# A change to a kernel

A Trainium2 kernel in raw Bass. Each change is traced through the code before it is run; then its result is given, and at the end why.

## The inputs

From the reference program:

~~~python
kernel_name = 'mk_decoder_preln_d1_seqx_r4_23ee3c'
~~~

The reference program's inputs, by name, type and shape:

~~~text
x: float32 [4, 512, 512]
ctx_512: float32 [4, 512, 128]
L0_attn_weight_qkv: float32 [3072, 512]
L0_attn_weight_proj: float32 [512, 2048]
L0_ffn_gate_w: float32 [8, 512]
L0_ffn_w1: float32 [8, 352, 512]
L0_ffn_w2: float32 [8, 352, 512]
L0_ffn_w3: float32 [8, 512, 352]
L0_ffn_sw1: float32 [704, 512]
L0_ffn_sw2: float32 [704, 512]
L0_ffn_sw3: float32 [512, 704]
~~~

## The kernel

This version passes the check below. Parts that the changes do not touch are left out, as marked.

~~~python
from collections import namedtuple
from contextlib import ExitStack
import concourse.bass as bass
from concourse import mybir
P = 128
ALU = mybir.AluOpType
ACT = mybir.ActivationFunctionType
AX_X = mybir.AxisListType.X
F32 = mybir.dt.float32
F32R = mybir.dt.float32r
BF16 = mybir.dt.bfloat16
BATCH, SEQ, HID = 4, 512, 512
TOK_TILES = SEQ // P
TILES = BATCH * TOK_TILES
KC = HID // P
# ... lines 16 to 20 left out
ATT_SCALE = float(D) ** -0.5
# ... lines 22 to 35 left out
class Count:
    def __init__(self, sem, start=0):
        self.sem, self.start, self.n = sem, start, 0
    def mark(self, ins):
        ins.then_inc(self.sem, 1)
        self.n += 1
        return self.start + self.n
    def seal(self, eng, ins):
        eng.wait_ge(self.sem, self.mark(ins))
# ... lines 45 to 130 left out
def turned(pe, dst, src, ident):
    return pe.matmul(dst, src, ident, start=True, stop=True, is_transpose=True)
# ... lines 133 to 138 left out
def gather_moments(eng, count, st, first, n, s_var):
# ... lines 140 to 145 left out
    eng.tensor_scalar(st["ve"][:, tiles], st["mv"][:, tiles, 1], EPS, None, ALU.add).then_inc(s_var, 1)
def roots(eng, count, st, first, n, s_pow, pow_value):
# ... lines 148 to 152 left out
    count.seal(eng, eng.tensor_scalar(nt, nt, -0.5, 1.5, ALU.mult, ALU.add))
    count.seal(eng, eng.tensor_tensor(rstd, rstd, nt, ALU.mult))
KV, XG, XD = 8, 4, 16
# ... lines 156 to 161 left out
VW = 32
# ... lines 163 to 175 left out
             (END + 1, 1): [("x", 0)], (END + 1, 3): [("x_low", 0), ("g", 0)]}
def cross_steps(m):
    ops = []
    for k in range(8):
        at = S_FIRST + S_UNITS * m + 2 * k
        units = [("s", n) for n in (at, at + 1) if n < S_UNITS * ITEMS]
        ops += units[0:1]
        if m < ITEMS:
            ops += [("st", 2 * k + 1), ("st", 2 * k)]
        ops += units[1:]
        if m == 0 and k in ITEM_OUTS:
            ops.append(("out", ITEM_OUTS[k]))
        ops += [("t",) + turn for turn in turns_in(m, k)]
        if 1 <= m <= ITEMS and k % 2:
            ops.append(("pv", k // 2))
        ops += [("f",) + op for op in EARLY_FFN.get((m, k), [])]
        ops.append(("end", k))
    return ops
X_TURNS = FIRST_TURNS + [op[1:] for item in range(ITEMS + 2) for op in cross_steps(item) if op[0] == "t"]
def taken(kind, n):
    return sum(what != "o" for what, _ in X_TURNS[:X_TURNS.index((kind, n)) + 1])
def score_of(u):
    return u // 8 * 2 + u % 2, u % 8 // 2
def block_of(n):
    return n // 8 * 2 + n % 2, n // 2 % TOK_TILES, n ^ 1
# ... lines 201 to 206 stand in the diff
ROWS_PAD = N_PAIR * PAIR
KINDS = EXPERTS + 1
PARTS = 3 * KINDS
TOP = 2
N_ROUTED = (TOP * BATCH * SEQ - EXPERTS) // P + EXPERTS
N_SMALL = EXPERTS + 1
N_BIG = (N_ROUTED - N_SMALL) // 2
assert 2 * N_BIG + N_SMALL == N_ROUTED
N_SLOT = N_BIG + N_SMALL
BIG = 2 * P
SORTED = N_ROUTED * P
THRESHOLDS = BATCH * SEQ // BIG
WC = 3
ROWS_LAST = WIDE - 2 * P
TAIL_TILES = 5
HEAD_TILES = TILES - TAIL_TILES
N_Y = HEAD_TILES + N_ROUTED + TAIL_TILES
RING = 3
Y_RING = 4
SMALL_AT = [(2 * i + 1) * N_SLOT // (2 * N_SMALL) for i in range(N_SMALL)]
BIG_AT = [s for s in range(N_SLOT) if s not in SMALL_AT]
COLUMN = {s: n for n, s in enumerate(BIG_AT + SMALL_AT)}
Step = namedtuple("Step", "x load y opens closes")
def ffn_steps():
    steps = [Step(t, n, t, n == 0, n == 1) for n in range(2) for t in range(2)]
# ... lines 232 to 258 left out
def logits_in(i):
    return range(*LOGITS_FROM[i:i + 2]) if i + 1 < len(LOGITS_FROM) else range(0)
# ... lines 261 to 263 left out
for step_n in range(N_FFN):
    TURNS += [("x", x) for x in turns_of(step_n)] + [("g", t) for t in logits_in(step_n)]
LAST_LOGITS = max(i for i in range(N_FFN) if len(logits_in(i)))
PICK_STEP = LAST_LOGITS + 1
RANK_STEP = PICK_STEP + 2
def mixed_tile(n):
    return n // 4 * 2 + n % 2, n // 2 % 2
def mixed_before(i):
    plan = {4: 4, 5: 8, 6: 13, 7: 18, 8: 23, 9: 28}
    return plan.get(i - TAIL_AT, 0) if i < N_FFN else TOP * TILES
def build(nc, x, ctx_in, w_qkv_t, w_proj_t, gate_t, w1_t, w2_t, w3_t, kinds, out):
    x_v = x.rearrange("b (t p) c -> b p t c", p=P)
    ctx_v = ctx_in.rearrange("b (t p) c -> b p t c", p=P)
    w1_v = w1_t.rearrange("(c p) n -> p c n", p=P)
    w2_v = w2_t.rearrange("(c p) n -> p c n", p=P)
    gate_v = gate_t.rearrange("(c p) e -> p c e", p=P)
    out_v = out.rearrange("b (t p) c -> b p t c", p=P)
    w_v = w_qkv_t.rearrange("(c p) (g n) -> g p c n", p=P, g=GROUPS)
    wo_v = w_proj_t.rearrange("(g h p) n -> g p h n", p=P, g=GROUPS)
    with ExitStack() as whole:
        def sem(name):
            return whole.enter_context(nc.semaphore(name))
        def keep(name, shape, dt=F32):
            return whole.enter_context(nc.sbuf_tensor(name, shape, dt))
        ps = whole.enter_context(nc.psum_tensor("ps", [P, 8, 512], F32))
        res = keep("res", [P, TILES, HID])
        ident = keep("ident", [P, P])
        norm = {n: keep(n, [P, TILES] + w) for n, w in (("stats", [6]), ("mv", [2]), ("ve", []), ("rstd", []),
# ... lines 292 to 297 stand in the diff
        s_dve = sem("s_dve")
        s_var = sem("s_var")
        s_pow = sem("s_pow")
        s_xn = sem("s_xn")
        s_xt = sem("s_xt")
        s_xh = sem("s_xh")
        s_xl = sem("s_xl")
        s_out = sem("s_out")
        s_wp = [sem(f"s_wp{n}") for n in range(NPROJ)]
        s_wo = sem("s_wo")
        s_wh = sem("s_wh")
        s_wl = sem("s_wl")
        s_s = sem("s_s")
        s_max = sem("s_max")
        s_exp = sem("s_exp")
        s_pn = sem("s_pn")
        s_t = sem("s_t")
        s_te = sem("s_te")
        s_pv = sem("s_pv")
        s_ah = sem("s_ah")
        s_al = sem("s_al")
        s_g = sem("s_g")
        s_q = sem("s_q")
        s_ql = sem("s_ql")
        s_tl = sem("s_tl")
        s_res = sem("s_res")
        S_BANK, T_BANK, O_BANK, G_BANK = 0, 2, 4, 6
# ... lines 325 to 335 left out
        s_xkl = sem("s_xkl")
        s_xks = sem("s_xks")
        s_xk3 = [sem(f"s_xk3{n}") for n in range(2)]
        s_xqh = sem("s_xqh")
        s_xql = sem("s_xql")
        s_xqs = sem("s_xqs")
        s_xq3 = [sem(f"s_xq3{n}") for n in range(4)]
        s_xmax = sem("s_xmax")
        s_mh = sem("s_mh")
        s_ml = sem("s_ml")
        s_ms = sem("s_ms")
        s_m3 = [sem(f"s_m3{n}") for n in range(2)]
        s_vx = sem("s_vx")
        s_od = sem("s_od")
        s_to = sem("s_to")
        s_xs = sem("s_xs")
        s_st = sem("s_st")
        s_xe = sem("s_xe")
        s_xpv = sem("s_xpv")
        s_oe = sem("s_oe")
        s_gw = sem("s_gw")
        s_fn = sem("s_fn")
        s_gt = sem("s_gt")
        s_gh = sem("s_gh")
        s_ft = sem("s_ft")
# ... lines 361 to 366 stand in the diff
        s_blank = sem("s_blank")
        s_num = sem("s_num")
        s_pick = sem("s_pick")
        s_rank = sem("s_rank")
        s_place = sem("s_place")
        s_tab = sem("s_tab")
        s_sort = sem("s_sort")
        s_xr = [sem(f"s_xr{n}") for n in range(4)]
        s_wd = [[sem(f"s_w{k}{n}") for n in range(RING)] for k in (1, 2, 3)]
        s_a1, s_a2, s_a3 = (sem(f"s_a{n}") for n in (1, 2, 3))
        s_b1, s_b2, s_b3 = (sem(f"s_b{n}") for n in (1, 2, 3))
        s_h1 = sem("s_h1")
        s_h2 = sem("s_h2")
        s_si = sem("s_si")
        s_hd = sem("s_hd")
        s_ht = sem("s_ht")
        s_hh = sem("s_hh")
        s_hl = sem("s_hl")
        s_y = sem("s_y")
        s_ya = sem("s_ya")
        s_yd = sem("s_yd")
        s_ys = [sem(f"s_ys{n}") for n in range(Y_RING)]
        s_back = [sem(f"s_back{n}") for n in range(8)]
        s_mix = sem("s_mix")
        H1, H2, HT, HY, TURN, LOGIT, RANK = 0, 1, 2, 6, 3, 5, 5
        XST, XS, XO, XT = 0, 3, 6, 7
# ... lines 393 to 399 left out
        xh = sba("xh", [P, KC, BATCH * SEQ], F32R)
        with ExitStack() as come:
            staged = come.enter_context(nc.sbuf_tensor("staged", [P, KC, BATCH * SEQ], F32))
        xl = sba("xl", [P, KC, BATCH * SEQ], F32R)
        wh = sba("wh", [P, KC, NPROJ * P], F32R)
        woh = sba("woh", [P, QPG, HID], F32R)
        with ExitStack() as come:
            w_raw = come.enter_context(nc.sbuf_tensor("w_raw", [P, KC, NPROJ * P], F32))
            wo_raw = come.enter_context(nc.sbuf_tensor("wo_raw", [P, QPG, HID], F32))
        wl = sba("wl", [P, KC, NPROJ * P], F32R)
# ... lines 410 to 455 left out
        def sbc(name, shape, dt=F32):
            return pc.enter_context(nc.sbuf_tensor(name, shape, dt))
        def block_of_weights(n):
            w12h, w3h = sbc(f"w12h{n}", [P, KC, 2, WIDE], F32R), sbc(f"w3h{n}", [P, WC, HID], F32R)
            with ExitStack() as come:
                w12_raw = come.enter_context(nc.sbuf_tensor(f"w12_raw{n}", [P, KC, 2, WIDE], F32))
                w3_raw = come.enter_context(nc.sbuf_tensor(f"w3_raw{n}", [P, WC, HID], F32))
            w12l, w3l = sbc(f"w12l{n}", [P, KC, 2, WIDE], F32R), sbc(f"w3l{n}", [P, WC, HID], F32R)
# ... lines 464 to 468 left out
        x_h = sbc("x_h", [P, 2, KC, P], F32R)
        x_l = sbc("x_l", [P, 2, KC, P], F32R)
        xg = sbc("xg", [P, 2, KC, P])
# ... lines 472 to 483 left out
        share = sbc("share", [P, TOP, TILES])
        pick = sbc("pick", [P, TOP, TILES, EXPERTS])
        chosen = sbc("chosen", [P, TILES, EXPERTS], BF16)
        place_f = sbc("place_f", [P, TOP, TILES])
        place = sbc("place", [P, TOP, TILES], mybir.dt.int32)
        total = sbc("total", [P, EXPERTS])
        counts_e = sbc("counts_e", [P, 2, EXPERTS])
        ends = sbc("ends", [P, 2, EXPERTS])
        begins = sbc("begins", [P, 2, EXPERTS])
        limit = sbc("limit", [P, EXPERTS])
        shift = sbc("shift", [P, EXPERTS])
        grid = sbc("grid", [P, 2, EXPERTS, EXPERTS])
        grid_s = sbc("grid_s", [P, N_SLOT, EXPERTS])
        grid_b = sbc("grid_b", [P, N_SMALL, EXPERTS])
        slot_f = sbc("slot_f", [P, N_SLOT])
        back_f = sbc("back_f", [P, N_SMALL])
        free_f = sbc("free_f", [P, N_SMALL])
        slot_i = sbc("slot_i", [P, N_SLOT], mybir.dt.int32)
        num_i = sbc("num_i", [P, N_BIG], mybir.dt.int32)
        number = sbc("number", [P, N_SLOT])
        back = sbc("back", [P, N_SMALL])
        rev = sbc("rev", [P, EXPERTS])
        full = sbc("full", [P, 2, THRESHOLDS])
        upto = sbc("upto", [P, EXPERTS, EXPERTS])
        before_t = sbc("before_t", [P, P], BF16)
# ... lines 509 to 519 stand in the diff
        k_way = nc.dram_tensor("k_way", (2, X_PART, KV, SEQ), F32).ap()
        q_way = nc.dram_tensor("q_way", (2, X_PART, 2 * XG, SEQ), F32).ap()
        m_way = nc.dram_tensor("m_way", (2, 2, 2, 2, SEQ), F32).ap()
        block = whole.enter_context(nc.Block())
        @block.sync
        def _(sp):
            for b in range(BATCH):
                sp.dma_start(res[:, b * TOK_TILES:(b + 1) * TOK_TILES, :], x_v[b]).then_inc(s_x[b], 16)
                if b == 0:
                    for n in range(NPROJ):
                        sp.dma_start(w_raw[:, :, columns(n)], w_v[0][:, :, columns(n)]).then_inc(s_wp[n], 16)
            sp.dma_start(wo_raw[:, :, :], wo_v[0]).then_inc(s_wo, 16)
            for g in range(GROUPS - 1):
                for n in range(NPROJ):
                    sp.wait_ge(s_g, chains_done(g, last_use(n)))
                    sp.dma_start(w_raw[:, :, columns(n)], w_v[g + 1][:, :, columns(n)]).then_inc(s_wp[n], 16)
                sp.wait_ge(s_g, chains_done(g + 1, TOK_TILES))
                sp.dma_start(wo_raw[:, :, :], wo_v[g + 1]).then_inc(s_wo, 16)
            sp.wait_ge(s_q, N_QKV * GROUPS)
            def context(b):
                if b:
                    sp.wait_ge(s_cp, b)
                    sp.wait_ge(s_vx, b)
                sp.dma_start(ctx_s[:, :, :], ctx_v[b]).then_inc(s_ctx, 16)
            def to_rows(way, hi, lo, s_hi, s_lo, value, s_kept):
# ... lines 545 to 603 left out
            def load_piece(which, load):
# ... lines 605 to 610 left out
                if load >= RING:
                    last = LOAD_LAST[load - RING]
                    if which < 2:
                        sp.wait_ge((s_h1, s_h2)[which], last + 1)
                    else:
                        sp.wait_ge(s_y, last + 1)
                if which < 2:
                    sp.dma_start(w12_raw[buf][:, :, which, :], (w1_v, w2_v)[which][:, :, bass.ds(block * WIDE, WIDE)])\
                        .then_inc(s_wd[which][buf], 16)
                else:
                    sp.dma_start(w3_raw[buf][:, :, :], w3_t[bass.ds(block * WIDE, WC * P), :]
                                 .rearrange("(i p) n -> p i n", p=P)).then_inc(s_wd[which][buf], 16)
# ... lines 623 to 637 left out
            for m in range(ITEMS):
# ... lines 639 to 656 left out
                if m == END - 4:
                    sp.dma_start(gate_s[:, :, :], gate_v).then_inc(s_gw, 16)
# ... lines 659 to 663 left out
            for which in range(3):
                load_piece(which, 1)
# ... lines 666 to 670 left out
            for which in range(3):
                load_piece(which, 2)
# ... lines 673 to 698 left out
        def _(pool):
            pool.memset(ident[:, :], 0.0).then_inc(s_cst, 1)
# ... lines 701 to 704 left out
            pool.affine_select(out=ident[:, :], in_=ident[:, :], compare_op=ALU.not_equal, fill=1.0, base=0,
# ... lines 706 to 746 left out
            def build_values(b):
# ... lines 748 to 752 left out
                for kv in range(KV):
                    ins = pool.tensor_tensor(vx[:, b % 2, kv, :, 0:XD], ctx_h[:, kv],
                                             one.unsqueeze(2).to_broadcast(shape), ALU.mult)
                ins.then_inc(s_vx, 1)
# ... lines 757 to 766 left out
            def add_result(n):
# ... lines 768 to 770 left out
                pool.tensor_tensor(dst, xo[:, n % 2].rearrange("p (t h) d -> p t (h d)", t=TOK_TILES), dst, ALU.add)\
# ... lines 772 to 824 left out
            pool.tensor_scalar(rev[:, :], numbers, -1.0, float(EXPERTS), ALU.mult, ALU.add).then_inc(s_num, 1)
            pool.tensor_scalar(back[:, :], number[:, 0:N_SMALL], -1.0, float(N_SMALL - 1), ALU.mult, ALU.add)\
                .then_inc(s_num, 1)
            for k in range(2):
                pool.tensor_scalar(full[:, k, :], number[:, 0:THRESHOLDS], float(BIG), float(k * P), ALU.mult, ALU.add)\
# ... lines 830 to 847 left out
        def _(pe):
            pe.wait_ge(s_cst, 6)
            def turn_tile(t):
# ... lines 851 to 853 left out
                for c in range(KC):
                    last = turned(pe, ps[:, S_BANK + t % 4, c * P:(c + 1) * P],
                                  staged[:, c, t * P:(t + 1) * P], ident[:, :])
# ... lines 857 to 859 left out
            def project(piece, b, bank, low_of=None):
                toks = slice(b * SEQ, (b + 1) * SEQ)
                parts = [(w[:, c, columns(piece)], xx[:, c, toks]) for w, xx in ((wh, xh), (wl, xh), (wh, xl))
                         for c in range(KC)]
                for n, (lhs, rhs) in enumerate(parts):
                    if low_of is not None and n == 2 * KC:
                        pe.wait_ge(s_xl, low_of)
                    ins = pe.matmul(ps[:, G_BANK + bank, :], lhs, rhs, start=(n == 0), stop=(n == len(parts) - 1))
                ins.then_inc(s_g, 1)
            def turn_v(bank):
                for t in range(TOK_TILES):
                    last = turned(pe, ps[:, T_BANK + bank, t * P:(t + 1) * P], v_t[:, t * P:(t + 1) * P], ident[:, :])
# ... lines 872 to 907 left out
            def turn_up(kind, n):
                if kind == "k":
                    pe.wait_ge(s_cp, n + 1)
                    for i in range(TOK_TILES):
                        ins = turned(pe, ps[:, XT, i * P:(i + 1) * P],
                                     ctx_p[:, i, :], ident[:, :])
                elif kind == "q":
                    pe.wait_ge(s_xn2, TOK_TILES * (n // (KV // 2) + 1))
                    at = n % (KV // 2) * P
                    for i in range(TOK_TILES):
                        ins = turned(pe, ps[:, XT, i * P:(i + 1) * P],
                                     xn[:, i, at:at + P], ident[:, :])
                else:
                    pe.wait_ge(s_ml, n + 1)
                    ins = turned(pe, ps[0:32, XT, 0:P], xm[:, n % 2].rearrange("p s l h -> p (s l h)"), ident[:, :])
                ins.then_inc({"k": s_kt, "q": s_qt, "m": s_mt}[kind], 1)
# ... lines 924 to 949 left out
            def group(g, place):
                for op, c, t, k in walk(place):
# ... lines 952 to 968 left out
                    elif op[0] == "turn":
                        pe.wait_ge(s_pn, N_UNIT * g + op[1] + 1)
                        pe.wait_ge(s_tl, turns_done(g, t) - 1)
                        for j in range(op[1] % TOK_TILES + 1):
                            ins = turned(pe, ps[:, T_BANK + (1 + t) % 2, j * P:(j + 1) * P],
                                               probs[op[1] % 4][:, j * P:(j + 1) * P], ident[:, :])
                        ins.then_inc(s_t, 1)
                    elif op[0] == "pv":
                        b, h = op[1] // QPG, op[1] % QPG
                        pe.wait_ge(s_tl, turns_done(g, t))
                        for j in reversed(range(TOK_TILES)):
                            for v, p in ((vh, pth), (vl, pth), (vh, ptl)):
                                pv = pe.matmul(ps[:, O_BANK + h % 2, j * P:], v[:, b % 2, j, :],
                                                p[:, 4 * j:3 * j + TOK_TILES, :].rearrange("p i n -> p (i n)"),
                                                start=(j == TOK_TILES - 1 and (v, p) == (vh, pth)), stop=True,
                                                skip_group_check=True)
# ... lines 985 to 999 left out
                    elif op[0] == "xt":
                        pe.wait_ge(s_xn, op[1] + 1)
                        chain_taken(g, place, c)
                        for j in range(KC):
                            ins = turned(pe, ps[:, G_BANK + c % 2, j * P:(j + 1) * P],
                                         staged[:, j, op[1] * P:(op[1] + 1) * P], ident[:, :])
                        ins.then_inc(s_g, 1)
# ... lines 1007 to 1022 left out
            def cross(m):
                for op in cross_steps(m):
                    if op[0] == "t":
# ... lines 1026 to 1033 left out
                        else:
                            pe.wait_ge(s_oe, n + 1)
                            for i in range(TOK_TILES):
                                ins = turned(pe, ps[:, XT, i * P:(i + 1) * P], o_t[:, n % 2, i * P:(i + 1) * P],
                                             ident[:, :])
                            ins.then_inc(s_ot, 1)
# ... lines 1040 to 1060 left out
                    elif op[0] == "pv":
# ... lines 1062 to 1069 left out
                        for h in range(XG):
                            ins = pe.matmul(ps[VW * h:VW * (h + 1), XO, :], vx[:, n // KV % 2, n % KV, j, :],
                                            xp[n % 2][:, h, j, :], start=(j == 0), stop=(j == TOK_TILES - 1),
                                            tile_position=(0, VW * h))
                        if j == TOK_TILES - 1:
                            ins.then_inc(s_xpv, 1)
            def bank_of_turn(kind, n):
                at = TURNS.index((kind, n))
                if at == 0:
                    pe.wait_ge(s_xmax, S_UNITS * ITEMS)
                if at >= 2:
                    before, m = TURNS[at - 2]
                    pe.wait_ge(s_gh if before == "g" else s_fl, m + 1)
                return TURN + at % 2
            def turn_row(bank, src):
                for c in range(KC):
                    ins = turned(pe, ps[:, bank, c * P:(c + 1) * P], src[:, c * P:(c + 1) * P], ident[:, :])
                return ins
            def turn_for_logits(t):
                pe.wait_ge(s_fn, t + 1)
                turn_row(bank_of_turn("g", t), fn_all[:, t, :]).then_inc(s_gt, 1)
            def turn_x(n):
                bank = bank_of_turn("x", n)
                if routed(n) is not None:
                    q = routed(n)
                    pe.wait_ge(s_xr[q % 4], 16 * (q // 4) + 16)
                    src = mixed[:, q % 4, :]
                elif n < HEAD_TILES:
                    pe.wait_ge(s_fn, n + 1)
                    src = fn_all[:, n, :]
                else:
# ... lines 1101 to 1114 stand in the diff
                pe.matmul(rank_ps[:, 0:EXPERTS * TILES], before_t[:, :], every, start=True, stop=True)
                for n in range(1, TILES + 1):
                    ins = pe.matmul(rank_ps[:, EXPERTS * n:], ones_b[:, :], every[:, 0:EXPERTS * (TILES + 1 - n)],
                                    start=False, stop=True, skip_group_check=True)
                ins.then_inc(s_rank, 1)
            def hidden(i):
                step = FFN[i]
                buf, xb = step.load % RING, step.x % 2
                first = LOAD_FIRST[step.load] == i
                if X_FIRST[step.x] == i:
                    pe.wait_ge(s_fl, step.x + 1)
                for k in range(2):
                    if first:
                        pe.wait_ge((s_b1, s_b2)[k], step.load + 1)
                    if i:
                        pe.wait_ge((s_si, s_hd)[k], i)
                    products(pe, ps[:, (H1, H2)[k], 0:WIDE],
                             [(f[:, xb, c, :], w[buf][:, c, k, :])
                              for w, f in ((w12h, x_h), (w12l, x_h), (w12h, x_l)) for c in range(KC)])\
                        .then_inc((s_h1, s_h2)[k], 1)
                    if k == 0:
                        for n in turns_of(i):
                            turn_x(n)
            def turn_hidden(i):
                pe.wait_ge(s_hd, i + 1)
                if i:
                    pe.wait_ge(s_hl, i)
                for k in range(WC):
                    n = P if k + 1 < WC else ROWS_LAST
                    ins = turned(pe, ps[0:n, HT, k * P:(k + 1) * P], hid[:, i % 2, k * P:k * P + n], ident[:, :])
                ins.then_inc(s_ht, 1)
            def results(i):
                step = FFN[i]
                buf, n = step.load % RING, step.y
                pe.wait_ge(s_hl, i + 1)
                if LOAD_FIRST[step.load] == i:
                    pe.wait_ge(s_b3, step.load + 1)
                if step.opens and n >= 2:
                    vector = routed(n - 2) is None
                    pe.wait_ge(s_yd if vector else s_ya, taken_by(n - 2, vector))
                pairs = []
                for a, w in ((hh, w3h), (hh, w3l), (hl, w3h)):
                    for k in range(WC):
                        rows = P if k + 1 < WC else ROWS_LAST
                        pairs.append((a[0:rows, i % 2, k, :], w[buf][0:rows, k, :]))
                for m, (lhs, rhs) in enumerate(pairs):
                    ins = pe.matmul(ps[:, HY + n % 2, :], lhs, rhs, start=(step.opens and m == 0),
                                    stop=(step.closes and m == len(pairs) - 1))
                ins.then_inc(s_y, 1)
            for m in range(ITEMS + 1):
                cross(m)
            pe.wait_ge(s_xe, S_UNITS * ITEMS)
            for i in range(N_FFN):
# ... lines 1168 to 1185 stand in the diff
            results(N_FFN - 2)
            results(N_FFN - 1)
        @block.scalar
        def _(act):
            act.nop().then_inc(s_exp, 1)
            act.nop().then_inc(s_te, 1)
            def high(t, bank):
                act.copy(xh[:, :, t * P:(t + 1) * P],
                         ps[:, bank, :].rearrange("p (c n) -> p c n", c=KC)).then_inc(s_xh, 1)
            def early_high(t):
                act.wait_ge(s_xt, t + 1)
                high(t, S_BANK + t % 4)
            def split_in(n, value):
                act.wait_ge(s_wp[n], value)
                act.copy(wh[:, :, columns(n)], w_raw[:, :, columns(n)]).then_inc(s_wh, 1)
            def take(piece, b, bank):
                name = PROJ_ORDER[piece]
                src = ps[:, G_BANK + bank, :]
                if piece == 0:
                    ins = act.copy(kh[:, b % 2, :], src)
                elif piece == 1:
                    ins = act.copy(v_t[:, :], src)
                else:
                    ins = act.mul(qh[:, name, :], src, ATT_SCALE)
                return ins
# ... lines 1211 to 1229 left out
            act.copy(vh[:, 0, :, :], ps[:, T_BANK + 1, :].rearrange("p (j d) -> p j d", j=TOK_TILES)).then_inc(s_te, 1)
            def take_turned(kind, n):
                act.wait_ge({"k": s_kt, "q": s_qt, "m": s_mt}[kind], n + 1)
                if kind == "m":
                    if n >= 2:
                        act.wait_ge(s_ms, 16 * (n - 1))
                    act.copy(m_t[0:32, n % 2, :], ps[0:32, XT, 0:P]).then_inc(s_ta, 1)
                else:
                    if n:
                        act.wait_ge({"k": s_xkl, "q": s_xql}[kind], n)
                    act.copy({"k": k_raw, "q": q_raw}[kind][:, :], ps[:, XT, :]).then_inc(s_ta, 1)
            def group(g, place):
                for op, c, t, k in walk(place):
# ... lines 1243 to 1246 left out
                    elif op[0] == "split_out":
                        if op[1] == 0:
                            act.wait_ge(s_wo, 16 * g + 16)
                        act.copy(woh[:, op[1], :], wo_raw[:, op[1], :]).then_inc(s_wh, 1)
                    elif op[0] == "split_in":
                        split_in(op[1], 16 * g + 32)
                    elif op[0] == "turn":
                        i = op[1] % TOK_TILES
                        act.wait_ge(s_t, turns_done(g, t))
                        act.copy(pth[:, i:4 * i + 1:3, :],
                                 ps[:, T_BANK + (1 + t) % 2, 0:(i + 1) * P].rearrange("p (j n) -> p j n", n=P))\
                           .then_inc(s_te, 1)
                    elif op[0] == "pv":
                        act.wait_ge(s_pv, N_HEAD * g + op[1] + 1)
                        act.copy(ah[:, op[1] % QPG, :], ps[:, O_BANK + op[1] % 2, :]).then_inc(s_ah, 1)
# ... lines 1262 to 1267 left out
                    elif op[0] == "chain":
                        act.wait_ge(s_t, turns_done(g, t))
                        act.copy(vh[:, op[2] % 2, :, :],
                                 ps[:, T_BANK + (1 + t) % 2, :].rearrange("p (j d) -> p j d", j=TOK_TILES))\
                           .then_inc(s_te, 1)
            group(0, FIRST)
            for g in range(1, GROUPS - 1):
                group(g, MIDDLE)
            group(GROUPS - 1, LAST)
            def cross(m):
                for op in cross_steps(m):
                    if op[0] == "st":
                        h, t, n = block_of(op[1])
                        n += S_UNITS * m
                        act.wait_ge(s_st, n + 1)
                        act.activation(xp[m % 2][:, h, t, :], ps[:, XST + n % 3, :], ACT.Exp,
                                       scale=X_SCALE).then_inc(s_xe, 1)
                    elif op[0] == "t" and op[1] != "o":
                        take_turned(op[1], op[2])
                    elif op[:2] == ("f", "g"):
                        take_for_logits(op[2])
                    elif op[:2] == ("f", "x"):
                        high_x(op[2])
                    elif op == ("pv", TOK_TILES - 1):
                        act.wait_ge(s_xpv, m)
                        act.copy(o_t[:, (m - 1) % 2, :], ps[:, XO, :]).then_inc(s_oe, 1)
# ... lines 1294 to 1302 stand in the diff
                    act.wait_ge(s_h2, X_LAST[n - 2] + 1)
                act.copy(x_h[:, n % 2], ps[:, TURN + TURNS.index(("x", n)) % 2, :].rearrange("p (c n) -> p c n", c=KC))\
                    .then_inc(s_fh, 1)
            def high_w(which, load):
                buf = load % RING
                act.wait_ge(s_wd[which][buf], 16 * (load // RING) + 16)
                if which < 2:
                    act.copy(w12h[buf][:, :, which, :], w12_raw[buf][:, :, which, :])\
                        .then_inc((s_a1, s_a2)[which], 1)
                else:
                    act.copy(w3h[buf][:, :, :], w3_raw[buf][:, :, :]).then_inc(s_a3, 1)
            def silu(i):
                act.wait_ge(s_h1, i + 1)
                if i >= 2:
                    act.wait_ge(s_ht, i - 1)
                act.activation(hid[:, i % 2, :], ps[:, H1, 0:WIDE], ACT.Silu).then_inc(s_si, 1)
            def high_hidden(i):
                act.wait_ge(s_ht, i + 1)
                if i >= 2:
                    act.wait_ge(s_y, i - 1)
                act.copy(hh[:, i % 2].rearrange("p k n -> p (k n)"), ps[:, HT, 0:WC * P]).then_inc(s_hh, 1)
            def take_result(n):
                q = routed(n)
                act.wait_ge(s_y, X_LAST[n] + 1)
                if q >= Y_RING:
                    act.wait_ge(s_ys[q % Y_RING], 16 * (q // Y_RING))
                act.copy(y_s[:, q % Y_RING, :], ps[:, HY + n % 2, :]).then_inc(s_ya, 1)
            for m in range(ITEMS + 2):
                cross(m)
            for i in range(N_FFN):
                ahead = FFN[i + 1].load if i + 1 < N_FFN and LOAD_FIRST[FFN[i + 1].load] == i + 1 else None
# ... lines 1334 to 1349 stand in the diff
                    take_result(FFN[i - 2].y)
                if i == PICK_STEP:
                    act.wait_ge(s_lb, 1)
                    act.activation(gprob[:, :, :], logit[:, :, :], ACT.Exp).then_inc(s_la, 1)
            high_hidden(N_FFN - 1)
        @block.vector
        def _(dve):
            dve.nop().then_inc(s_res, 1)
            dve.nop().then_inc(s_tl, 1)
            count = Count(s_dve)
            def low(t, bank):
                dve.wait_ge(s_xh, t + 1)
                cols = slice(t * P, (t + 1) * P)
                dve.tensor_tensor(xl[:, :, cols], ps[:, bank, :].rearrange("p (c n) -> p c n", c=KC),
                                  xh[:, :, cols].bitcast(F32), ALU.subtract).then_inc(s_xl, 1)
            def moments_of(b):
                dve.wait_ge(s_x[b], 16)
                moments(dve, count, res[:, b * TOK_TILES:(b + 1) * TOK_TILES, :], norm, b * TOK_TILES, TOK_TILES, s_var)
            def roots_of(b):
                roots(dve, count, norm, b * TOK_TILES, TOK_TILES, s_pow, b + 1)
            def normal(dst, t):
                return dve.tensor_scalar(dst, res[:, t, :], mv[:, t, 0:1], rstd[:, t:t + 1], ALU.subtract, ALU.mult)
            def turnable(t):
                dve.tensor_scalar(staged[:, :, t * P:(t + 1) * P], res[:, t, :].rearrange("p (c n) -> p c n", c=KC),
                                  mv[:, t, 0:1], rstd[:, t:t + 1], ALU.subtract, ALU.mult).then_inc(s_xn, 1)
            def low_chain(piece, b, bank, value):
                dve.wait_ge(s_q, value)
                src = ps[:, G_BANK + bank, :]
                if piece == 0:
                    ins = dve.tensor_tensor(kl[:, b % 2, :], src, kh[:, b % 2, :].bitcast(F32), ALU.subtract)
                else:
                    h = PROJ_ORDER[piece]
                    ins = dve.scalar_tensor_tensor(ql[:, h, :], src, ATT_SCALE, qh[:, h, :].bitcast(F32), ALU.mult,
                                                   ALU.subtract)
                ins.then_inc(s_ql, 1)
# ... lines 1385 to 1399 left out
            def maxima(g, u):
                w = (u % TOK_TILES + 1) * P
                dve.wait_ge(s_s, N_UNIT * g + u + 1)
                dve.tensor_tensor_reduce(probs[u % 4][:, 0:w], ps[:, S_BANK + u % 2, 0:w], mask[:, SEQ - w:],
                                         -1.0, LARGEST, ALU.add, ALU.min,
# ... lines 1405 to 1439 left out
            def maximum(u, bank):
# ... lines 1441 to 1445 left out
                dve.tensor_reduce(xmax[:, m % 2, h % 2, h // 2, i:i + 1], ps[:, bank, :], AX_X, ALU.max,
# ... lines 1447 to 1465 left out
            def output(tile, bank, ready):
                dve.wait_ge(s_g, ready)
                dve.tensor_tensor(res[:, tile, :], ps[:, bank, :], res[:, tile, :], ALU.add).then_inc(s_res, 1)
# ... lines 1469 to 1593 left out
                    elif op[:2] == ("f", "x_low"):
                        low_x(op[2])
                    if op[0] == "end" and m < ITEMS:
                        norm_piece(m // KV, m % KV, op[1])
                    if op[:2] == ("t", "o"):
                        n = op[2]
                        dve.wait_ge(s_ot, n + 1)
                        o = ps[:, XT, :].rearrange("p (g d) -> p g d", d=VW)
                        pending = n, count.mark(dve.reciprocal(xrec[:, :], o[:, :, XD]))
            def normal_row(dst, t):
                normal(dst, t).then_inc(s_fn, 1)
            def early_row(t):
                if t == 0:
                    dve.wait_ge(s_qt, KV // 2 * BATCH)
                normal_row(fn_all[:, t, :], t)
            def low_x(n):
                dve.wait_ge(s_fh, n + 1)
                dve.tensor_tensor(x_l[:, n % 2], ps[:, TURN + TURNS.index(("x", n)) % 2, :].rearrange("p (c n) -> p c n", c=KC),
                                  x_h[:, n % 2].bitcast(F32), ALU.subtract).then_inc(s_fl, 1)
            def low_w(which, load):
                buf = load % RING
                dve.wait_ge((s_a1, s_a2, s_a3)[which], load + 1)
                if which < 2:
                    lo, hi, raw = w12l[buf][:, :, which, :], w12h[buf][:, :, which, :], w12_raw[buf][:, :, which, :]
                else:
# ... lines 1619 to 1624 stand in the diff
                        .then_inc((s_a1, s_a2)[which], 1)
                else:
                    dve.tensor_copy(w3h[0][:, :, :], w3_raw[0][:, :, :]).then_inc(s_a3, 1)
                low_w(which, 0)
            def gated(i):
                dve.wait_ge(s_h2, i + 1)
                dve.wait_ge(s_si, i + 1)
                dve.tensor_tensor(hid[:, i % 2, :], ps[:, H2, 0:WIDE], hid[:, i % 2, :], ALU.mult).then_inc(s_hd, 1)
            def low_hidden(i):
                dve.wait_ge(s_hh, i + 1)
                dve.tensor_tensor(hl[:, i % 2].rearrange("p k n -> p (k n)"), ps[:, HT, 0:WC * P],
                                  hh[:, i % 2].rearrange("p k n -> p (k n)").bitcast(F32), ALU.subtract).then_inc(s_hl, 1)
            def add_result(n):
                t = tile_of(n)
                dve.wait_ge(s_y, X_LAST[n] + 1)
                if n == N_Y - 1:
                    dve.wait_ge(s_mix, TOP * TILES)
                dve.tensor_tensor(res[:, t, :], ps[:, HY + n % 2, :], res[:, t, :], ALU.add).then_inc(s_yd, 1)
            def mix(n):
                t, r = mixed_tile(n)
                if r:
                    dve.wait_ge(s_mix, n - 1)
                elif t < TILES - 1:
                    dve.wait_ge(s_yd, t + 1)
                dve.wait_ge(s_back[n % 8], 16 * (n // 8) + 16)
                dve.scalar_tensor_tensor(res[:, t, :], mixed[:, n % 8, :], share[:, r, t:t + 1], res[:, t, :],
                                         ALU.mult, ALU.add).then_inc(s_mix, 1)
# ... lines 1652 to 1655 left out
            def softmax_and_picks():
                dve.wait_ge(s_lg, TILES)
                count.seal(dve, dve.tensor_reduce(gmax[:, :], gate_ps, AX_X, ALU.max))
                dve.tensor_tensor(logit[:, :, :], gate_ps, spread(gmax[:, :]), ALU.subtract).then_inc(s_lb, 1)
                dve.wait_ge(s_la, 1)
                count.seal(dve, dve.tensor_reduce(gmax[:, :], gprob[:, :, :], AX_X, ALU.add))
# ... lines 1662 to 1664 left out
                for r in range(TOP):
                    count.seal(dve, dve.tensor_reduce(share[:, r, :], gprob[:, :, :], AX_X, ALU.max))
                    count.seal(dve, dve.tensor_tensor(ghit[:, :, :], gprob[:, :, :], spread(share[:, r, :]), ALU.is_equal))
                    count.seal(dve, dve.tensor_tensor(ghit[:, :, :], ghit[:, :, :], per_tile(rev[:, :]), ALU.mult))
                    count.seal(dve, dve.tensor_reduce(gkey[:, :], ghit[:, :, :], AX_X, ALU.max))
                    count.seal(dve, dve.tensor_tensor(pick[:, r], ghit[:, :, :], spread(gkey[:, :]), ALU.is_equal))
                    if r == 0:
                        count.seal(dve, dve.tensor_scalar(ghit[:, :, :], pick[:, 0], -4.0, None, ALU.mult))
                        count.seal(dve, dve.tensor_tensor(gprob[:, :, :], gprob[:, :, :], ghit[:, :, :], ALU.add))
                dve.tensor_tensor(chosen[:, :, :], pick[:, 0], pick[:, 1], ALU.add).then_inc(s_pick, 1)
            def places():
# ... lines 1676 to 1681 left out
                count.seal(dve, dve.tensor_reduce(counts_e[:, :, :], grid[:, :, :, :], AX_X, ALU.add))
# ... lines 1683 to 1685 left out
                count.seal(dve, dve.tensor_reduce(ends[:, :, :], grid[:, :, :, :], AX_X, ALU.add))
                count.seal(dve, dve.tensor_tensor(begins[:, :, :], ends[:, :, :], counts_e[:, :, :], ALU.subtract))
                count.seal(dve, dve.tensor_scalar(limit[:, :], counts_e[:, 1, :], float(BIG), None, ALU.mult))
                count.seal(dve, dve.tensor_scalar(shift[:, :], begins[:, 0, :], -float(P), float((N_ROUTED - 1) * P),
                                                  ALU.mult, ALU.add))
                count.seal(dve, dve.scalar_tensor_tensor(shift[:, :], ends[:, 1, :], -float(BIG), shift[:, :],
                                                         ALU.mult, ALU.add))
# ... lines 1693 to 1696 left out
                count.seal(dve, dve.tensor_tensor(gpos[:, :, :], rank, per_tile(total[:, :]), ALU.add))
                count.seal(dve, dve.tensor_tensor(ghit[:, :, :], ghit[:, :, :], gpos[:, :, :], ALU.add))
                for r in range(TOP):
                    count.seal(dve, dve.tensor_tensor(pick[:, r], pick[:, r], ghit[:, :, :], ALU.mult))
                    count.seal(dve, dve.tensor_reduce(place_f[:, r, :], pick[:, r], AX_X, ALU.add))
                dve.tensor_copy(place[:, :, :], place_f[:, :, :]).then_inc(s_place, 1)
            def slots():
# ... lines 1704 to 1710 left out
                count.seal(dve, dve.tensor_reduce(slot_f[:, :], grid_s[:, :, :], AX_X, ALU.add))
                count.seal(dve, dve.tensor_tensor(grid_b[:, :, :], along(back[:, :], N_SMALL), over(ends[:, 0, :], N_SMALL),
                                                  ALU.is_ge))
                count.seal(dve, dve.tensor_reduce(back_f[:, :], grid_b[:, :, :], AX_X, ALU.add))
                count.seal(dve, dve.tensor_scalar(free_f[:, :], back_f[:, :], float(EXPERTS), None, ALU.is_ge))
                count.seal(dve, dve.scalar_tensor_tensor(small, small, float(EXPERTS), free_f[:, :], ALU.subtract, ALU.mult))
                count.seal(dve, dve.tensor_tensor(small, small, back_f[:, :], ALU.add))
# ... lines 1718 to 1721 left out
            for i in range(N_FFN):
# ... lines 1723 to 1738 left out
                for t in logits_in(i + 1):
# ... lines 1740 to 1754 left out
                if TAIL_AT - 1 - TAIL_TILES <= i < TAIL_AT - 1:
                    normal_row(fn[:, i - (TAIL_AT - 1 - TAIL_TILES), :], HEAD_TILES + i - (TAIL_AT - 1 - TAIL_TILES))
                for n in range(mixed_before(i), mixed_before(i + 1)):
                    mix(n)
            low_hidden(N_FFN - 1)
            add_result(N_Y - 1)
def kernel(x, ctx_512, L0_attn_weight_qkv, L0_attn_weight_proj, L0_ffn_gate_w, L0_ffn_w1, L0_ffn_w2, L0_ffn_w3,
           L0_ffn_sw1, L0_ffn_sw2, L0_ffn_sw3):
    import numpy as np
    import concourse.bacc as bacc
    from concourse.bass_utils import run_bass_kernel_spmd
    f32 = np.float32
    def rows(experts, shared):
        experts = np.asarray(experts)
        n = experts.shape[0] * experts.shape[1]
        all_rows = np.zeros((ROWS_PAD, HID), f32)
        all_rows[:n] = experts.reshape(n, HID)
        all_rows[n:ROWS] = np.asarray(shared)
        return all_rows
    kinds = np.zeros((PARTS, ROWS_PAD), np.dtype("bfloat16"))
    for part in range(3):
        for e in range(KINDS):
            kinds[part * KINDS + e, e * WIDE:(e + 1) * WIDE if e < EXPERTS else ROWS] = 1
    arrays = {
        "x": np.ascontiguousarray(x),
# ... lines 1780 to 1786 stand in the diff
        "kinds": kinds,
    }
    nc = bacc.Bacc("TRN2", target_bir_lowering=False, num_devices=1)
    args = [nc.dram_tensor(f"in_{n}", a.shape, mybir.dt.from_np(a.dtype), kind="ExternalInput").ap()
            for n, a in arrays.items()]
    out = nc.dram_tensor("out", (BATCH, SEQ, HID), F32, kind="ExternalOutput").ap()
    build(nc, *args, out)
    r = run_bass_kernel_spmd(nc, [{f"in_{n}": a for n, a in arrays.items()}], core_ids=[0])
    return r.results[0]["out"]
~~~

## The check

Each version is built for the chip and then run in the instruction-level simulator with its race detector on. The run must end, and the outputs must be finite and agree with the reference within bounds. A version can fail by a data race, a semaphore race, a deadlock, NaN or inf, wrong values, a read of memory that it has not written, or a refusal by the build. The simulator fills memory that was never written with NaN and refuses most reads of bytes that still belong to an earlier tile.

## Change 1, to the kernel above

~~~diff
--- before.py
+++ after.py
@@ -201,6 +201,7 @@
 def half_of(h, rows):
     return slice(h % 2 * SLOT, h % 2 * SLOT + rows)
 EXPERTS, WIDE, SHARED = 8, 352, 704
+GW = P // KC
 ROWS = EXPERTS * WIDE + SHARED
 PAIR = 2 * P
 N_PAIR = 2 * (-(-ROWS // (2 * PAIR)))
@@ -292,6 +293,7 @@
                                                         ("nt", []))}
         mv, rstd = norm["mv"], norm["rstd"]
         ones = keep("ones", [P, 1])
+        same = keep("same", [P, EXPERTS])
         half = keep("half", [P, TOK_TILES])
         s_x = [sem(f"s_x{b}") for b in range(BATCH)]
         s_cst = sem("s_cst")
@@ -361,6 +363,9 @@
         s_fh = sem("s_fh")
         s_fl = sem("s_fl")
         s_lg = sem("s_lg")
+        s_lp = sem("s_lp")
+        s_lc = sem("s_lc")
+        s_same = sem("s_same")
         s_la = sem("s_la")
         s_lb = sem("s_lb")
         s_zero = sem("s_zero")
@@ -509,11 +514,13 @@
         ones_b = sbc("ones_b", [P, P], BF16)
         weights_1 = block_of_weights(1)
         sbc("behind", [P, 3 * SEQ + 160])
-        gate_s = sbc("gate_s", [P, KC, EXPERTS])
+        gate_s = sbc("gate_s", [P, KC, GW])
+        part_s = sbc("part_s", [P, 2, P])
         weights = [block_of_weights(0), weights_1, weights_2]
         w12_raw, w3_raw, w12h, w12l, w3h, w3l = ([w[k] for w in weights] for k in range(6))
         pc.close()
         gate_ps = ps[:, LOGIT, 0:EXPERTS * TILES].rearrange("p (t e) -> p t e", t=TILES)
+        part_ps = [ps[:, LOGIT, (1 + n) * P:(2 + n) * P] for n in range(2)]
         rank_ps = ps[:, RANK, 0:EXPERTS * (TILES + 1)]
         rows_x = nc.dram_tensor("rows_x", (SORTED, HID), F32).ap()
         rows_y = nc.dram_tensor("rows_y", (SORTED, HID), F32).ap()
@@ -1101,14 +1108,22 @@
                     pe.wait_ge(s_fn, TILES + TAIL_TILES)
                     src = fn[:, tile_of(n) - HEAD_TILES, :]
                 turn_row(bank, src).then_inc(s_ft, 1)
-            def logits(t):
+            def logit_parts(t):
                 pe.wait_ge(s_gh, t + 1)
                 if t == 0:
                     pe.wait_ge(s_gw, 16)
+                if t >= 2:
+                    pe.wait_ge(s_lc, t - 1)
                 for c in range(KC):
-                    ins = pe.matmul(gate_ps[:, t, :], xg[:, t % 2, c, :], gate_s[:, c, :], start=(c == 0), stop=True,
-                                    skip_group_check=True)
-                ins.then_inc(s_lg, 1)
+                    ins = pe.matmul(part_ps[t % 2][GW * c:GW * (c + 1), :], gate_s[:, c, :], xg[:, t % 2, c, :],
+                                    start=True, stop=True, tile_position=(0, GW * c))
+                ins.then_inc(s_lp, 1)
+            def logits(t):
+                pe.wait_ge(s_lc, t + 1)
+                if t == 0:
+                    pe.wait_ge(s_same, 1)
+                pe.matmul(gate_ps[:, t, :], part_s[:, t % 2, :], same[:, :], start=True, stop=True,
+                          skip_group_check=True).then_inc(s_lg, 1)
             def ranks():
                 pe.wait_ge(s_pick, 1)
                 every = chosen[:, :, :].rearrange("p t e -> p (t e)")
@@ -1168,18 +1183,23 @@
                 hidden(i)
                 if i == 0:
                     cross(ITEMS + 1)
-                    logits(0)
+                    logit_parts(0)
                     pe.wait_ge(s_od, ITEMS)
                 for t in logits_in(i):
                     turn_for_logits(t)
                     if t > logits_in(i)[0]:
-                        logits(t - 1)
+                        logit_parts(t - 1)
+                    if t > logits_in(i)[0] + 1 or t == 1:
+                        logits(max(t - 2, 0))
                 if i:
                     turn_hidden(i - 1)
                 if len(logits_in(i)):
-                    logits(logits_in(i)[-1])
+                    logit_parts(logits_in(i)[-1])
+                    logits(logits_in(i)[-2])
                 if i >= 2:
                     results(i - 2)
+                if len(logits_in(i)):
+                    logits(logits_in(i)[-1])
                 if i == RANK_STEP:
                     ranks()
             turn_hidden(N_FFN - 1)
@@ -1294,9 +1314,14 @@
             def take_for_logits(t):
                 act.wait_ge(s_gt, t + 1)
                 if t >= 2:
-                    act.wait_ge(s_lg, t - 1)
+                    act.wait_ge(s_lp, t - 1)
                 act.copy(xg[:, t % 2], ps[:, TURN + TURNS.index(("g", t)) % 2, :].rearrange("p (c n) -> p c n", c=KC))\
                     .then_inc(s_gh, 1)
+            def take_part(t):
+                act.wait_ge(s_lp, t + 1)
+                if t >= 2:
+                    act.wait_ge(s_lg, t - 1)
+                act.copy(part_s[:, t % 2, :], part_ps[t % 2]).then_inc(s_lc, 1)
             def high_x(n):
                 act.wait_ge(s_ft, n + 1)
                 if n >= 2:
@@ -1334,16 +1359,22 @@
                 if ahead is not None and ahead > 1:
                     high_w(0, ahead)
                 silu(i)
+                if i == 0:
+                    take_part(0)
                 for n in turns_of(i):
                     high_x(n)
                 for t in logits_in(i):
                     take_for_logits(t)
+                    if t > logits_in(i)[0]:
+                        take_part(t - 1)
                 if ahead == 1:
                     high_w(0, ahead)
                 if ahead is not None:
                     high_w(1, ahead)
                 if i:
                     high_hidden(i - 1)
+                if len(logits_in(i)):
+                    take_part(logits_in(i)[-1])
                 if i and LOAD_FIRST[FFN[i].load] == i:
                     high_w(2, FFN[i].load)
                 if i >= 2 and routed(FFN[i - 2].y) is not None:
@@ -1619,6 +1650,9 @@
                     lo, hi, raw = w3l[buf][:, :, :], w3h[buf][:, :, :], w3_raw[buf][:, :, :]
                 dve.tensor_tensor(lo, raw, hi.bitcast(F32), ALU.subtract).then_inc((s_b1, s_b2, s_b3)[which], 1)
             def first_w(which):
+                if which == 0:
+                    dve.tensor_reduce(same[:, :], ident[:, :].rearrange("p (c e) -> p e c", c=KC)[:, 0:EXPERTS, :], AX_X,
+                                      ALU.add).then_inc(s_same, 1)
                 dve.wait_ge(s_wd[which][0], 16)
                 if which < 2:
                     dve.tensor_copy(w12h[0][:, :, which, :], w12_raw[0][:, :, which, :])\
@@ -1780,7 +1814,7 @@
         "ctx": np.ascontiguousarray(ctx_512),
         "w_qkv_t": np.ascontiguousarray(np.asarray(L0_attn_weight_qkv).T),
         "w_proj_t": np.ascontiguousarray(np.asarray(L0_attn_weight_proj).T),
-        "gate_t": np.ascontiguousarray(np.asarray(L0_ffn_gate_w).T),
+        "gate_t": np.pad(np.asarray(L0_ffn_gate_w).T, ((0, 0), (0, GW - EXPERTS))),
         "w1_t": np.ascontiguousarray(rows(L0_ffn_w1, L0_ffn_sw1).T),
         "w2_t": np.ascontiguousarray(rows(L0_ffn_w2, L0_ffn_sw2).T),
         "w3_t": rows(np.asarray(L0_ffn_w3).transpose(0, 2, 1), np.asarray(L0_ffn_sw3).T),
~~~

### Trace

1. Hunks in order.
   - `GW = P // KC` = 32.
   - `same` [P, 8] fp32 is added.
   - Semaphores `s_lp`, `s_lc`, `s_same` are added.
   - `gate_s` widens to [P, 4, 32], `part_s` [P, 2, P] is added, and `part_ps` is two 128-column views of bank `LOGIT` = 5.
   - PE: `logits` splits into `logit_parts` (four column tiles) and `logits` (a sum through `same`), and the FFN loop calls both.
   - ACT: `take_for_logits` now waits on `s_lp`, and `take_part` is new and is called in the loop.
   - DVE: `first_w(0)` makes `same`.
   - Host: `gate_t` is padded to 32 columns.

2. Is the algebra right? Each part is `gate_s[:, c, :]`.T @ `xg[:, t % 2, c, :]`, which is [32, 128] at partitions 32c to 32c+31, with `tile_position=(0, GW * c)`. The Trainium skill (TensorE) asks that the column tile equal the output's start partition, and 0/32/64/96 do. `same[p, e]` sums `ident[p, 32c + e]` over c, which is 1 where p % 32 == e, for e < 8. `part_s.T @ same` is then [128 tokens, 8], the sum over c. Padded columns 8 to 31 are zeros from `np.pad`, so all 128 partitions of `part_ps` are finite and written. The algebra closes.

3. Who writes `same` and `gate_s` first? `first_w(0)` writes `same` before `low_w(0, 0)` increments `s_b1`, which `hidden(0)` needs, and `logits(0)` also waits `s_same` 1. `ident` comes from the pool engine. PE waits `s_cst` 6, and DVE has long consumed PE turns by way of ACT (`s_xh`), so the chain orders it. The `gate_s` DMA moves a [512, 32] view into [P, 4, 32], and `s_gw` 16 is waited at t = 0. `np.pad` may keep Fortran order for a transposed array. The values are right by index, and how the runner takes such an array is not printed.

4. Slots of `xg` and `part_s`. `take_for_logits(t)` rewrites `xg[t % 2]` after `s_lp` >= t-1, meaning parts 0..t-2 are done, so its last reader is finished. `take_part(t)` rewrites `part_s[t % 2]` after `s_lg` >= t-1, meaning logits 0..t-2 are done. `logit_parts(t)` rewrites `part_ps[t % 2]` after `s_lc` >= t-1, meaning copy t-2 is done. At t = 2 each value is 1 and at t = 15 each is 14. Byte by byte there is no overlap.

5. Does the loop deadlock? `LOGITS_FROM` is left out; step 0 is taken as starting at t = 1, since tile 0 is handled in `EARLY_FFN`.
   - PE: `hidden(0)`, `cross(ITEMS + 1)`, `logit_parts(0)`, turn 1, `logits(0)` waiting `s_lc` 1. ACT: `silu(0)`, then `take_part(0)`, which waits `s_lp` 1. This is met.
   - t = 2: PE turns 2 and runs parts 1 after `s_gh` 2. t = 3: parts 2 need `s_gh` 3 and `s_lc` 1, and `logits(1)` needs `s_lc` 2, which ACT gives after `take_for_logits(2)`.
   - Last L: PE does `turn_hidden(i - 1)`, `logit_parts(L)`, `logits(L - 1)`, results, `logits(L)`. ACT does `take_part(L - 1)`, weight copies, `high_hidden(i - 1)`, `take_part(L)`. `high_hidden(i - 1)` needs `s_y` >= i-2, given by the previous step's results. `take_part(L)` needs `s_lg` L-1, given in the loop at t = L, or at the end of the step before when the step is short.
   No cycle appears. `logits_in(i)[-2]` would fail on a range of length one, and the table that decides this is not printed.

6. Accumulation bits. Each part and each `logits(t)` is one matmul with `start=True`. The Trainium skill (PSUM) states that the first matmul clears bits over the bank, not data, and nothing in bank 5 accumulates during this span. `ranks` comes after `s_pick`, hence after all copies. This closes.

7. Who touches bank 5 at the same time? `part_ps` lies at columns 128 to 383 and `gate_ps` at 0 to 127 of the same 2 KiB bank, across all four quadrants. Formerly only PE used this bank until `s_lg` reached `TILES`; now ACT reads it midway with `act.copy(part_s[:, t % 2, :], part_ps[t % 2])`. PE's trip t = 3 against ACT's trip t = 2:
   - ACT runs `take_for_logits(2)` (`s_gh` = 3), then `take_part(1)`, reading columns 256 to 383 of bank 5.
   - PE runs `logit_parts(2)` as soon as `s_gh` >= 3 and `s_lc` >= 1, writing columns 128 to 255 of bank 5.
   `take_part(1)` raises `s_lc` to 2, but `logit_parts(2)` asks only for 1. PE is released by the very copy that precedes `take_part(1)` on ACT, so the two start together unless one is delayed.

8. Does another wait order them? `turn_for_logits(3)` before it waits through `bank_of_turn` on `s_gh` or `s_fl` for the turn two earlier, not on `s_lc`. `pe.wait_ge(s_fn, t + 1)` concerns DVE. Nothing makes PE wait for copy 1.
   A second pair is alike. `logits(1)` writes `gate_ps` after `s_lc` >= 2, while ACT's `take_part(2)` needs only `s_lp` 3, which `logit_parts(2)` has already given, and `s_lg` >= 1. Matmul and copy in one bank are unordered again. Near the end, `logits(L - 1)` against `take_part(L)` repeats it.

9. Do different columns save it? The Trainium skill (PSUM) says that a TensorE write and a ScalarE read in one bank and quadrant at once collide even at disjoint columns, with an error and wrong data for the reader. Part tiles cover quadrants 0 to 3 in turn and the copy covers all of them, so quadrants do not separate the two. Other printed PSUM double buffers (such as `TURN + at % 2`, `HY + n % 2`, `T_BANK + (1 + t) % 2`) alternate whole banks; this one alternates columns.

10. Space. `gate_s` grows by 384 B, `part_s` adds 1024 B and `same` adds 32 B. The total cannot be formed because the phase allocations are left out. What lies under the shifted `block_of_weights(0)` is likewise unprinted.

11. Weighing. Values, slots and semaphore counts close. The finding is that PE's writes to bank 5 in `logit_parts` and `logits` are unordered with ACT's `take_part` reads of the same bank and quadrants, from the first FFN step that has three or more logits tiles. Overlap is likely in ordinary timing. The remaining doubt is whether the checker judges by bank or only by bytes, since byte ranges alone are clean. The forecast is a PSUM bank conflict, reported as a data race.

Verdict before the run: it fails with a data race (chance of passing: 32 in 100).

### Result

The version failed with a data race.

~~~text
PsumBankConflict: PSUM bank conflict (core 0): PE WRITE(ps) and the earlier Activation READ(ps) both use PSUM bank 5, partitions 0-31, and nothing orders them: the earlier instruction is Activation instruction #1348 and engine PE is only synchronized with Activation instructions through #1347.
Prior Instruction I-17696 : ACT TensorCopy wait:S[s_lp]>=2 out=[dt.float32@part_s_set+128:[[256, 128], [1, 128]]] in=[dt.float32@ps_set+2816:[[4096, 128], [1, 128]]]  update:S[s_lc]++1
Current Instruction I-11367 :  PE Matmult wait:S[s_lc]>=1 out=[dt.float32@ps_set+2688:[[4096, 32], [1, 128]]] in=[dt.float32@xg_set:[[1024, 128], [1, 128]], dt.float32@gate_s_set:[[128, 128], [1, 32]]] start_tensor_calc=True stop_tensor_calc=True tile_size=(128, 32) tile_position=(0, 0) 
~~~

## Trying a fix

Steps 7 and 8 found this. ACT #1348, waiting `s_lp` 2, is `take_part(1)`; the matmul waiting `s_lc` 1 is the first column tile of `logit_parts(2)`, in bank 5, partitions 0-31. The second pair, `logits(t)` against `take_part(t + 1)`, needs a wait too.

~~~diff
--- before.py
+++ after.py
@@ -1113,6 +1113,6 @@
                 if t == 0:
                     pe.wait_ge(s_gw, 16)
-                if t >= 2:
-                    pe.wait_ge(s_lc, t - 1)
+                if t:
+                    pe.wait_ge(s_lc, t)
                 for c in range(KC):
                     ins = pe.matmul(part_ps[t % 2][GW * c:GW * (c + 1), :], gate_s[:, c, :], xg[:, t % 2, c, :],
@@ -1320,6 +1320,6 @@
             def take_part(t):
                 act.wait_ge(s_lp, t + 1)
-                if t >= 2:
-                    act.wait_ge(s_lg, t - 1)
+                if t:
+                    act.wait_ge(s_lg, t)
                 act.copy(part_s[:, t % 2, :], part_ps[t % 2]).then_inc(s_lc, 1)
             def high_x(n):
~~~

Copy t now follows parts t and logits t-1, and parts t+1 follow copy t, so every access to bank 5 by PE and ACT is ordered. PE issues logits t-1 before parts t+1 at loop ends and step boundaries alike, and ACT issues copy t-1 before `high_hidden`, so no cycle appears. No space is added. The remaining risk is a second fault, likely in the left-out allocations under the shifted weight blocks. Chance of passing: 77 in 100.

The patched version passed the check.

The patched version was not run on a chip. The patch cures the fault: by the code, PE writes and ACT copies in bank 5 are now ordered, with both pairs covered. The run tested its two hunks only together. Given up is the overlap of copy t with `logit_parts(t + 1)` and `logits(t - 1)`, which the bank rule forbids anyway, so the second column range of `part_ps` now buys no overlap. That no cycle appears rested in part on `LOGITS_FROM`, which is left out; the run ended without a deadlock.

## Why change 1 failed

The deciding rule is on the PSUM page of the Trainium skill: two engines in one bank and quadrant must be ordered, even at disjoint columns. Before the change, from the first `logits` matmul on, only PE used bank 5 until `s_lg` reached `TILES`, so queue order was enough.

The page reports a hardware error and wrong data for colliding reads, so a chip run would be expected to go wrong if the two overlap in time (not run).

The trace in hindsight. The forecast was right, and step 7 decided it. Step 7's "Formerly only PE used this bank" holds only from the first `logits` matmul on: in the attention phase ACT copies `O_BANK + op[1] % 2`, which can be bank 5. That does not touch the finding. Another false claim is in step 11: "from the first FFN step that has three or more logits tiles". Two suffice: with first tile f, `logit_parts(f + 1)` after the loop still waits only `s_gh` >= f+2 and `s_lc` >= f, and neither covers `take_part(f)`.

The second pair in step 8, `logits(1)` against `take_part(2)`, is genuine by the code (not run alone); the patched version orders it. The message settles that the checker judges by bank. The patched version's run settles the doubts about `np.pad`, `[-2]` and space. Step 5 took the start of step 0 from left-out `LOGITS_FROM`; "likely in ordinary timing" was a guess.

To carry over. When a PSUM double buffer alternates column ranges inside one bank while one engine writes and another reads, check that every write of one engine and every read of the other that share a bank and quadrant are ordered one way or the other, and not only those of the same slot. Disjoint columns do not separate them; different quadrants or different banks do. The same holds for any two engines in one bank and quadrant, two readers included.
